# A change to a kernel

A Trainium2 kernel in raw Bass. Each change is traced through the code before it is run; then its result is given, and at the end why.

## The inputs

From the reference program:

~~~python
kernel_name = 'mk_prb_d1_jaxref_r4_4a2708'
_drawn_inputs = setup_inputs
def setup_inputs(seed: int=0):
    np.random.seed(seed)
    _w = jnp.asarray
    def _L0_attn_setup():
        import jax, jax.numpy as jnp
        import numpy as np
        B, S, D_MODEL, H, D = (2, 512, 256, 16, 64)
        SCALE = 1.0 / float(np.sqrt(D))
        def _rope(t, c, s):
            d2 = t.shape[-1] // 2
            t1, t2 = (t[..., :d2], t[..., d2:])
            return jnp.concatenate([t1 * c - t2 * s, t1 * s + t2 * c], axis=-1)
        key = jax.random.key(seed)
        ks = jax.random.split(key, 5)
        x = jax.random.normal(ks[0], (B, S, D_MODEL), jnp.float32)
        qkv_w = jax.random.normal(ks[1], (3 * H * D, D_MODEL), jnp.float32) * 0.02
        out_w = jax.random.normal(ks[2], (D_MODEL, H * D), jnp.float32) * 0.02
        bias_p = jax.random.uniform(ks[3], (H, 1, 1), jnp.float32) * 2.0
        bias_a = jax.random.uniform(ks[4], (H, 1, 1), jnp.float32)
        rope_freqs = 10000.0 ** (-jnp.arange(D // 2, dtype=jnp.float32) / (D // 2))
        return {'x': x, 'qkv_w': qkv_w, 'out_w': out_w, 'bias_p': bias_p, 'bias_a': bias_a, 'rope_freqs': rope_freqs}
    _L0_attn_in = _L0_attn_setup()
    def _L0_ffn_setup():
        import jax, jax.numpy as jnp
        import numpy as np
        key = jax.random.key(seed)
        k1, k2, k3, k4 = jax.random.split(key, 4)
        B, T, M = (4, 512, 256)
        E, F = (16, 1024)
        x = jax.random.normal(k1, (B, T, M), dtype=jnp.float32) * 0.02
        Wg = jax.random.normal(k2, (M, E), dtype=jnp.float32) * 0.02
        w1 = jax.random.normal(k3, (E, M, F), dtype=jnp.float32) * 0.02
        w2 = jax.random.normal(k4, (E, F, M), dtype=jnp.float32) * 0.02
        return {'x': x, 'Wg': Wg, 'w1': w1, 'w2': w2}
    _L0_ffn_in = _L0_ffn_setup()
    _d = {'L0_attn_x': _L0_attn_in['x'], 'L0_attn_qkv_w': _L0_attn_in['qkv_w'], 'L0_attn_out_w': _L0_attn_in['out_w'], 'L0_attn_bias_p': _L0_attn_in['bias_p'], 'L0_attn_bias_a': _L0_attn_in['bias_a'], 'L0_attn_rope_freqs': _L0_attn_in['rope_freqs'], 'L0_ffn_Wg': _L0_ffn_in['Wg'], 'L0_ffn_w1': _L0_ffn_in['w1'], 'L0_ffn_w2': _L0_ffn_in['w2']}
    _x0 = _d['L0_attn_x']
    _d['L0_attn_x'] = jax.random.normal(jax.random.fold_in(jax.random.key(seed), 1), (8, 512, 256), dtype=_x0.dtype)
    del _x0
    return _d
def setup_inputs(seed=0):
    import zlib
    import numpy as np
    out = dict(_drawn_inputs(seed))
    spreads = {}
    factors = {'L0_attn_rope_freqs': 64.0,
     'L0_ffn_Wg': 3.836,
     'L0_ffn_w1': 4.492,
     'L0_ffn_w2': 3.725,
     'L0_attn_bias_p': 2.733,
     'L0_attn_bias_a': 3.211}
    for name, (base, spread) in spreads.items():
        noise = np.random.default_rng([zlib.crc32(name.encode()), seed]).standard_normal(out[name].shape)
        drawn = base * np.exp(spread * noise) if base else spread * noise
        out[name] = jnp.asarray(drawn.astype(out[name].dtype))
    for name, factor in factors.items():
        out[name] = (out[name] * factor).astype(out[name].dtype)
    return out
~~~

## The kernel

This version passes the check below. Parts that the changes do not touch are left out, as marked.

~~~python
import math
from contextlib import ExitStack
import concourse.bass as bass
from concourse import mybir
F32 = mybir.dt.float32
F16 = mybir.dt.float16
I32 = mybir.dt.int32
U32 = mybir.dt.uint32
ALU = mybir.AluOpType
ACT = mybir.ActivationFunctionType
AX_X = mybir.AxisListType.X
P = 128
BANK = 512
NB, S, M = 8, 512, 256
H, D = 16, 64
E, F, C = 16, 1024, 256
TOK = NB * S
NT = TOK // P
TPB = S // P
KT = M // P
NG, HG = 4, 4
SW = S + (TPB - 1) * P
# ... lines 23 to 31 left out
def dve_linker(dve, sem):
    count = [0]
    def link(ins, now=True):
        count[0] += 1
        ins.then_inc(sem, 1)
        if now:
            dve.wait_ge(sem, count[0])
    return link
# ... lines 40 to 48 left out
def layer(nc, x, qkv_w, out_w, bias_p, bias_a, rope_freqs, wg, w1, w2, out):
# ... lines 50 to 55 left out
    with ExitStack() as whole:
        def keep(name, shape, dt=F32):
            return whole.enter_context(nc.sbuf_tensor(name, shape, dt))
        def sem(name):
            return whole.enter_context(nc.semaphore(name))
# ... lines 61 to 63 left out
        trig = keep("trig", [P, 3, S])
        scale = keep("scale", [P, 2])
        inverse = keep("inverse", [P, 2])
        score_scale = keep("score_scale", [P, 1])
        y_scale = keep("y_scale", [P, 1])
        coef = keep("coef", [P, H])
        slope = keep("slope", [P, H])
        strips = keep("strips", [P, H, SW])
        xcur = keep("xcur", [P, 2, KT, S], F16)
        x_loaded = sem("x_loaded")
        o_sb, o_stored = sem("o_sb"), [sem(f"o_stored{r}") for r in range(2)]
        with ExitStack() as early:
            raw = early.enter_context(nc.sbuf_tensor("raw", [P, 2, 2, 2048], F32))
            xa = early.enter_context(nc.sbuf_tensor("xa", [P, NT, M], F32))
            ones = early.enter_context(nc.sbuf_tensor("ones", [P, P], F32))
# ... lines 79 to 95 stand in the diff
        block = whole.enter_context(nc.Block())
        @block.sync
        def _(sp):
            prepare_on["sync"](sp)
# ... lines 100 to 125 left out
def load_expert(eng, raw, w, w1, w2, e, r, loaded):
    if w == 0:
        eng.dma_start(raw[:, r, 0, :].rearrange("p (k f) -> p k f", k=KT),
                      w1[e].rearrange("(k p) f -> p k f", p=P)).then_inc(loaded, 16)
    else:
        eng.dma_start(raw[:, r, 1, :].rearrange("p (t m) -> p t m", m=M),
# ... lines 132 to 145 stand in the diff
    flat = raw[:].rearrange("p r w n -> p (r w n)")
    wraw = flat[:, 0:3 * H * D * M // P].rearrange("p (t m) -> p t m", m=M)
    wo_raw = flat[:, 3 * H * D * M // P:].rearrange("p (t n) -> p t n", n=H * D)
    junk = strips[:, H - 3:H, :].rearrange("p h s -> p (h s)")[:, 0:2048]
# ... lines 150 to 154 left out
    before = sb("before", [P, P], F16)
# ... lines 156 to 166 left out
    ang = sb("ang", [P, S])
    turns = sb("turns", [P, S])
# ... lines 169 to 178 stand in the diff
    psg = ctx.enter_context(nc.psum_tensor("psg", [P, 2, BANK], F32))
    bank_of = [psx[0][:, 0, :], psx[0][:, 1, :], psx[1][:, 0, :], psx[1][:, 1, :], psw[0][:], psw[1][:]]
# ... lines 181 to 187 stand in the diff
    xn_ready, xn_act, xn_pool = sem("xn_ready"), sem("xn_act"), sem("xn_pool")
    xt_ps, xt_hi, xt_lo, xt_32 = sem("xt_ps"), sem("xt_hi"), sem("xt_lo"), sem("xt_32")
    w_ps, w_hi = sem("w_ps"), sem("w_hi")
    wg_padded, logits_t, logits_sb, logits_ready = sem("wg_padded"), sem("logits_t"), sem("logits_sb"), sem("logits_ready")
    shifted, exps = sem("shifted"), sem("exps")
    onehot_ready, counted, counts_sb, located = sem("onehot_ready"), sem("counted"), sem("counts_sb"), sem("located")
    placed, gate_ready = sem("placed"), sem("gate_ready")
    ang_ready, sin_ready, cos_squared = sem("ang_ready"), sem("sin_ready"), sem("cos_squared")
    slope_ready = sem("slope_ready")
    routes_stored = sem("routes_stored")
    zero_ready, slots_zeroed = sem("zero_ready"), sem("slots_zeroed")
    NW = 3 * H * D // P * KT // 4
    NWO = H * D // P // 2
    ORDER = [k * (NW // KT) + 2 * third + c for third in range(3) for k in range(KT) for c in range(2)] + list(range(NW, NW + NWO))
    logits = psg[:].rearrange("p a (t e) -> p (a t) e", e=EP)[:, :, 0:E]
# ... lines 203 to 208 stand in the diff
        for b in range(NB):
            load_x(b)
        for b in range(NB):
            sp.wait_ge(xt_lo, b + 1)
            sp.dma_start(xt_dram[b], xth[:, b % 2].rearrange("p h k s -> p (h k s)")).then_inc(xt_stored[b % 2], 16)
            if b in WEIGHTS_BEHIND[0:3]:
                q = WEIGHTS_BEHIND.index(b)
                third = wraw[:, 8 * q:8 * q + 8, :]
                sp.dma_start(third, qkv_w[q * H * D:(q + 1) * H * D].rearrange("(t p) m -> p t m", p=P)).then_inc(ld_w[q], 16)
            elif b == WEIGHTS_BEHIND[3]:
                sp.dma_start(wo_raw, out_w.rearrange("(t p) n -> p t n", p=P)).then_inc(ld_w[3], 16)
        for r in range(2):
            sp.wait_ge(xt_stored[r], 16 * (NB // 2))
        for r in range(2):
# ... lines 223 to 233 stand in the diff
        nc.gpsimd.iota(iota_e[:], pattern=[[0, NT], [1, E]], base=0, channel_multiplier=0).then_inc(dist_ready, 1)
        nc.gpsimd.iota(pos[:], pattern=[[1, S]], base=0, channel_multiplier=0).then_inc(dist_ready, 1)
        nc.gpsimd.memset(ident[:], 0.0).then_inc(pool_chain, 1)
        nc.gpsimd.memset(onesh[:], 1.0).then_inc(pool_chain, 1)
        nc.gpsimd.memset(ones[:], 1.0).then_inc(pool_chain, 1)
        pool.wait_ge(pool_chain, 3)
        nc.gpsimd.affine_select(out=ident[:], in_=ident[:], compare_op=ALU.not_equal, fill=1.0, base=0,
                                pattern=[[-1, P]], channel_multiplier=1).then_inc(const_ready, 1)
        nc.gpsimd.affine_select(out=before[:], in_=onesh[:], compare_op=ALU.is_gt, fill=0.0, base=0,
                                pattern=[[1, P]], channel_multiplier=-1).then_inc(const_ready, 1)
        nc.gpsimd.memset(zeros[:], 0.0).then_inc(zero_ready, 1)
# ... lines 245 to 261 stand in the diff
                nc.gpsimd.tensor_scalar(xa[:, t, :], xa[:, t, :], moments[:, t, 0:1], sd[:, 1, t:t + 1],
                                        ALU.subtract, ALU.mult).then_inc(xn_pool, 1)
            if g < 2:
                pool.wait_ge(zero_ready, 1)
# ... lines 266 to 274 stand in the diff
            nc.scalar.activation(sin, cos, ACT.Sin).then_inc(sin_ready, 1)
        elif step == 1:
            nc.scalar.activation(nsin, cos, ACT.Sin, scale=-1.0).then_inc(sin_ready, 1)
        else:
            act.wait_ge(sin_ready, 2)
            nc.scalar.activation(cos, cos, ACT.Sin, scale=0.5).then_inc(sin_ready, 1)
    def cosines(dve):
        dve.wait_ge(sin_ready, 3)
        nc.vector.tensor_tensor(cos, cos, cos, ALU.mult).then_inc(cos_squared, 1)
        dve.wait_ge(cos_squared, 1)
        nc.vector.tensor_scalar(cos, cos, -2.0, 1.0, ALU.mult, ALU.add)
    def logs(act, heads):
        act.wait_ge(dist_cast, 1)
        act.wait_ge(slope_ready, 1)
        for h in heads:
            nc.scalar.activation(strips[:, h, :], strips[:, 0, :], ACT.Ln, bias=1.0,
                                 scale=slope[:, h:h + 1]).then_inc(ln_ready, 1)
    def on_scalar(act):
        def deviations(g):
            act.wait_ge(var_ready, g + 1)
            tiles = slice(g * GT, (g + 1) * GT)
# ... lines 296 to 302 stand in the diff
        def keep_logits(b):
            act.wait_ge(logits_t, b + 1)
# ... lines 305 to 313 left out
        act.dma_start(wg_sb[:, :, 0:E], wg.rearrange("(k p) e -> p k e", p=P)).then_inc(ld_wg, 16)
        act.dma_start(slope[:], bias_a.rearrange("h a b -> (a b) h").to_broadcast([P, H])).then_inc(ld_small, 16)
        act.dma_start(raw_p[:], bias_p.rearrange("h a b -> (a b) h").to_broadcast([P, H])).then_inc(ld_small, 16)
# ... lines 317 to 338 left out
        logs(act, range(1, 4))
        act.wait_ge(scale_ready, 1)
        for i in range(NW + NWO):
            act.wait_ge(w_ps, i + 1)
            which = 0 if i < NW else 1
# ... lines 344 to 351 stand in the diff
            for b in range(g * NB // GROUPS, (g + 1) * NB // GROUPS):
                dve.wait_ge(ld_x[b], 16)
                for t in range(b * TPB, (b + 1) * TPB):
                    last = nc.vector.bn_stats(stats[:, t, :], xa[:, t, :])
            link(last)
            for t in range(g * GT, (g + 1) * GT):
                last = nc.vector.bn_aggr(moments[:, t, :], stats[:, t, :])
            last.then_inc(var_ready, 1)
        def normalise(g):
# ... lines 361 to 363 left out
            link(nc.vector.reciprocal(a, y))
            link(nc.vector.scalar_tensor_tensor(out=b, in0=moments[:, tiles, 1], scalar=eps[:, 0:1], in1=a, op0=ALU.add, op1=ALU.mult))
            link(nc.vector.tensor_tensor(c, y, b, ALU.add))
            link(nc.vector.tensor_scalar(c, c, 0.5, None, ALU.mult))
# ... lines 368 to 374 stand in the diff
        def distances():
            dve.wait_ge(dist_ready, 1)
            link(nc.vector.tensor_scalar(strips[:, 2, :].bitcast(I32), strips[:, 0, :].bitcast(I32), 15, None, ALU.bitwise_and), now=False)
            link(nc.vector.tensor_copy(strips[:, 1, :], strips[:, 0, :].bitcast(I32)))
            nc.vector.tensor_scalar(later_tiles[:], strips[:, 2, :].bitcast(I32), 0, None, ALU.is_equal).then_inc(mod_ready, 1)
            nc.vector.scalar_tensor_tensor(out=strips[:, 0, :], in0=strips[:, 1, :], scalar=-1.0, in1=strips[:, 1, :],
                                           op0=ALU.mult, op1=ALU.max).then_inc(dist_cast, 1)
# ... lines 382 to 385 left out
        def angles():
            dve.wait_ge(ld_small, 16 * 6)
# ... lines 388 to 394 left out
        def transposed_low(b):
            dve.wait_ge(xt_hi, b + 1)
            nc.vector.tensor_tensor(xth[:, b % 2, 1], psx[b % 2][:], xth[:, b % 2, 0], ALU.subtract).then_inc(xt_lo, 1)
        def quarter(v, h):
            return v[:, h * GT:(h + 1) * GT]
        def spread_quarter(v):
            return v.unsqueeze(2).to_broadcast([P, GT, E])
# ... lines 402 to 408 stand in the diff
            link(nc.vector.tensor_tensor(eq, eq, low, ALU.mult))
            link(nc.vector.tensor_reduce(first, eq, AX_X, ALU.min))
            nc.vector.tensor_tensor(quarter(onehot_t, h), low, spread_quarter(first), ALU.is_equal).then_inc(onehot_ready, 1)
            link(nc.vector.tensor_scalar(quarter(col[:, 5, :], h), first, float(C), float(E * C), ALU.mult, ALU.add), now=False)
# ... lines 413 to 415 left out
        def place(h):
# ... lines 417 to 424 stand in the diff
        nc.vector.memset(eps[:], EPS)
        distances()
        lanes_below()
        statistics(0)
# ... lines 429 to 434 stand in the diff
                hot(g - 2)
# ... lines 436 to 445 left out
        keep_counts(2)
# ... lines 447 to 453 stand in the diff
        link(nc.vector.tensor_copy(n2[:, 1:2], psg[:, 0, E + 3:E + 4]))
# ... lines 455 to 460 stand in the diff
            for (o, v), (h, _) in zip(weight_views(wt[1], wot[1], bank_of[i % 6], ORDER[i], NW), weight_views(wt[0], wot[0], bank_of[i % 6], ORDER[i], NW)):
                last = nc.vector.scalar_tensor_tensor(out=o, in0=v, scalar=scale[:, which:which + 1], in1=h,
                                                      op0=ALU.mult, op1=ALU.subtract)
# ... lines 464 to 491 stand in the diff
                                               xa[:, b * TPB + t, k * P:(k + 1) * P], ident[:])
            last.then_inc(xt_ps, 1)
        def logits_of(b):
# ... lines 495 to 497 left out
            for k in range(KT):
                for t in range(TPB):
                    last = nc.tensor.matmul(psw[0][EP * t:EP * t + EP, 0:P], wg_sb[:, k, :], xt32[:, b % 2, k, t * P:(t + 1) * P],
                                            start=(k == 0), stop=(k == KT - 1), tile_position=(0, EP * t))
            last.then_inc(logits_t, 1)
        def turn_logits(b):
            pe.wait_ge(logits_sb, b + 1)
            at = b % 4 * P
            nc.tensor.transpose(psg[:, b // 4, at:at + P], turned_logits[:, b % 2], ident[:]).then_inc(logits_ready, 1)
        def places(h):
# ... lines 508 to 517 left out
            for c in range(h + 1):
                later = SW - S + (h - c) * P
                last = nc.tensor.matmul(psw[1][:, P:2 * P], counts[:, c], later_tiles[:, later:later + P], start=False, stop=(c == h))
            last.then_inc(located, 1)
        def turn_weight(i):
# ... lines 523 to 528 left out
            for q in range(4):
# ... lines 530 to 535 left out
                last = nc.tensor.transpose(bank_of[i % 6][:, q * P:(q + 1) * P], src, ident[:])
# ... lines 537 to 554 left out
        places(3)
        for i in range(3, NW + NWO):
# ... lines 557 to 563 stand in the diff
        k = 2 * (i - nw)
        return [(wo[:, k:k + 2, :], bank.rearrange("p (k n) -> p k n", k=2))]
    per = nw // KT
    k, c = i // per, i % per * BANK
    if c >= 2 * H * D:
        return [(w[:, k, c:c + BANK], bank)]
    found = []
    for g in range(2):
        a = c + g * HG * D
        for f in range(2):
            found.append((w[:, k, a + f * P:a + (f + 1) * P].rearrange("p (h j) -> p h j", h=HG),
# ... lines 575 to 584 stand in the diff
    n_rows, n_hid, n_dt = 2 * CT * M, 4 * FT * C, 4 * KT * C
    rows = xa_flat[:, 0:n_rows].rearrange("p (r t m) -> p r t m", r=2, t=CT)
    eo = xa_flat[:, n_rows:2 * n_rows].rearrange("p (r t m) -> p r t m", r=2, t=CT)
    at = 4 * n_rows
    dt = xa_half[:, at:at + n_dt].rearrange("p (r a k c) -> p r a k c", r=2, a=2, k=KT)
# ... lines 590 to 594 left out
    scale = sb("scale_e", [P, 2, 2])
    inverse = sb("inverse_e", [P, 2])
# ... lines 597 to 599 left out
    psh = [ctx.enter_context(nc.psum_tensor(f"psh{i}", [P, BANK], F32)) for i in range(4)]
    psd = ctx.enter_context(nc.psum_tensor("psd", [P, KT, C], F32))
    psn = ctx.enter_context(nc.psum_tensor("psn_e", [P, BANK], F32))
    pso = [ctx.enter_context(nc.psum_tensor(f"pso{i}", [P, CT, M], F32)) for i in (1, 0)][::-1]
# ... lines 604 to 617 left out
    def there(e):
        return not isinstance(e, int) or 0 <= e < E
# ... lines 620 to 622 left out
    def on_sync(sp):
        def load(n, r):
            e = 2 * n + r
            first = isinstance(e, int) and e < 2
            if not first:
                sp.wait_ge(w1_lo, 2 * e - 2)
                load_expert(sp, raw, 0, w1, w2, e, r, ld_w[r][0])
                sp.wait_ge(d_ps, e - 1)
            if isinstance(e, int) and e == 0:
                sp.wait_ge(scattered, 16 * NT)
            sp.dma_start(rows[:, r], rows_v[e]).then_inc(ld_rows[r], 16)
# ... lines 634 to 639 stand in the diff
    def on_gpsimd(pool):
        def store(n, r):
            e = 2 * n + r
            pool.wait_ge(o_sb, e + 1)
            pool.dma_start(eo_v[e], eo[:, r]).then_inc(o_stored[r], 16)
        over_experts(store)
    def on_scalar(act):
        def w2_high(n, r, half):
# ... lines 648 to 652 left out
            nc.scalar.activation(whi[:, r, 1, cols], raw[:, r, 1, cols], ACT.Copy, scale=scale[:, r, 1:2]).then_inc(w2_hi, 1)
# ... lines 654 to 664 left out
        def squares(n, r):
            e = 2 * n + r
            wait(act, n2_ready, e - 1)
            for w in range(2):
                act.wait_ge(ld_w[r][w], 16 * n + 16)
                wait(act, sq_done, 2 * e + w)
                nc.scalar.activation(junk[:], raw[:, r, w, :], ACT.Square, accum_out=wsq[:, r, w:w + 1]).then_inc(sq_done, 1)
# ... lines 672 to 678 stand in the diff
            act.wait_ge(o_ps, e + 1)
            wait(act, o_stored[r], 16 * n)
            nc.scalar.activation(eo[:, r], pso[r][:], ACT.Copy, scale=un[:, r, 0:1]).then_inc(o_sb, 1)
        def one(n, r):
            e = 2 * n + r
            for q in range(4):
                if there(e):
                    hidden(n, r, q)
                if q < 2 and there(e + 1):
                    w2_high(n + r, 1 - r, q)
# ... lines 689 to 703 stand in the diff
        squares(0, 1)
        over_experts(one, lead=1)
    def on_vector(dve):
        def scales(n, r):
            e = 2 * n + r
            c = [0]
            def link(ins):
                c[0] += 1
                ins.then_inc(scaling, 1)
                dve.wait_ge(scaling, e * SCALING + c[0])
# ... lines 714 to 717 left out
            wait(dve, o_sb, e - 1)
# ... lines 719 to 734 left out
        def rows_low(n, r):
            dve.wait_ge(d_hi, 2 * n + r + 1)
            nc.vector.tensor_tensor(dt[:, r, 1], psd[:], dt[:, r, 0], ALU.subtract).then_inc(d_lo, 1)
        def hidden_low(n, r, q):
            dve.wait_ge(h_hi, 4 * (2 * n + r) + q + 1)
            nc.vector.scalar_tensor_tensor(out=hid[:, r, 1, 2 * q:2 * q + 2, :], in0=psh[q][:].rearrange("p (f c) -> p f c", f=2), scalar=0.0,
                                           in1=hid[:, r, 0, 2 * q:2 * q + 2, :], op0=ALU.max, op1=ALU.subtract).then_inc(h_lo, 1)
        def one(n, r):
            e = 2 * n + r
            nxt = (n + r, 1 - r)
# ... lines 745 to 747 left out
            for q in range(4):
                if there(e):
                    hidden_low(n, r, q)
                if q == 1 and there(e + 1):
                    weight_low(*nxt, 0, 0)
            before_rows = isinstance(e, int) and e < 0
            if there(e + 1) and not before_rows:
# ... lines 755 to 765 stand in the diff
        PARTS = ((0, 0), (0, 1), (1, 0))
        split = (whi, wlo)
        def turn_rows(n, r):
            e = 2 * n + r
            pe.wait_ge(ld_rows[r], 16 * n + 16)
            wait(pe, d_lo, e)
            for k in range(KT):
                for t in range(CT):
                    last = nc.tensor.transpose(psd[:, k, t * P:(t + 1) * P], rows[:, r, t, k * P:(k + 1) * P], ident[:])
            last.then_inc(d_ps, 1)
# ... lines 776 to 780 left out
        def hidden(n, r):
# ... lines 782 to 784 left out
            for q in range(4):
                wait(pe, h_lo, 4 * e + q - 3)
                for f in range(2):
                    m = 0
                    for k in range(KT):
                        for a, b in PARTS:
                            fc = k * F + (2 * q + f) * P
                            last = nc.tensor.matmul(psh[q][:, f * C:(f + 1) * C], split[a][:, r, 0, fc:fc + P],
# ... lines 793 to 795 left out
        def rows_out(n, r):
            e = 2 * n + r
            pe.wait_ge(w2_lo, 2 * e + 2)
            wait(pe, o_sb, e - 1)
            for t in range(CT):
                m = 0
                for f in range(FT):
                    if t == 0 and f % 2 == 0:
                        pe.wait_ge(h_lo, 4 * e + f // 2 + 1)
                    for a, b in PARTS:
                        last = nc.tensor.matmul(pso[r][:, t, :], hid[:, r, a, f, t * P:(t + 1) * P],
                                                split[b][:, r, 1, f * M:(f + 1) * M], start=(m == 0), stop=(m == 3 * FT - 1))
                        m += 1
            last.then_inc(o_ps, 1)
        def one(n, r):
            e = 2 * n + r
            if there(e):
                hidden(n, r)
            before_rows = isinstance(e, int) and e < 0
            if before_rows:
                norms(0, r)
            if there(e + 1):
                turn_rows(n + r, 1 - r)
            if there(e):
                rows_out(n, r)
            if there(e + 2) and not before_rows:
                norms(n + 1, r)
        over_experts(one, lead=1)
    return {"sync": on_sync, "gpsimd": on_gpsimd, "scalar": on_scalar, "vector": on_vector, "tensor": on_tensor}
def attention(nc, sem, ctx, x, out, xt_dram, xcur, x_loaded, o_sb, o_stored, expert_dram, source_dram, gate_dram, ident,
              wt, wot, trig, score_scale, y_scale, strips):
    def sb(name, shape, dt=F32):
        return ctx.enter_context(nc.sbuf_tensor(name, shape, dt))
# ... lines 829 to 848 left out
    gate = sb("gate_now", [P, TPB])
# ... lines 850 to 852 left out
    ps_s = [ctx.enter_context(nc.psum_tensor(f"ps_s{i}", [P, BANK], F32)) for i in range(HG)]
    ps_t = ctx.enter_context(nc.psum_tensor("ps_t", [P, 2, BANK], F32))
    ps_o = ctx.enter_context(nc.psum_tensor("ps_o", [P, BANK], F32))
    ps_x = ctx.enter_context(nc.psum_tensor("ps_x", [P, BANK], F32))
# ... lines 857 to 863 stand in the diff
    residual_loaded, y_stored = sem("residual_loaded"), sem("y_stored")
# ... lines 865 to 876 left out
    filled, x_free = sem("filled"), sem("x_free")
# ... lines 878 to 880 left out
    shifted, sums_scaled = sem("max_shifted"), sem("sums_scaled")
# ... lines 882 to 886 left out
    def fills_before(b, l):
        n = 2 * FILLS + PAIRS * b + l
        n = n - (min(max(l - 6, 0), 2) if b == 0 else 2)
        if b == NB - 1:
            n -= sum(m // 8 >= 2 and m % 8 < FILLS for m in range(l))
        return n
# ... lines 893 to 908 left out
    def on_sync(sp):
# ... lines 910 to 945 left out
    def on_gpsimd(pool):
# ... lines 947 to 951 left out
        def rotate(F, w, fills):
            pool.wait_ge(x_free, fills)
            if w and F >= 2:
                pool.wait_ge(multiplied, F - 1)
            pool.wait_ge(parts_lo, 2 * F + w)
            p = prods1 if (F, w) == (1, 1) else prods
            nc.gpsimd.tensor_tensor(rot[:], p[:, 0:2, :], p[:, 2:4, :], ALU.add).then_inc(rotated, 1)
        def low(F, w):
# ... lines 960 to 974 left out
        def gather(b, half):
            pool.wait_ge(routes_loaded, 32 * b + 32)
            wait(pool, combined, 2 * b + half - 1)
            for i in range(2 * half, 2 * half + 2):
                nc.gpsimd.indirect_dma_start(
                    got[:, i, :], None, expert_dram[:, :],
                    bass.IndirectOffsetOnAxis(ap=source[:, i:i + 1], axis=0),
                    bounds_check=E * C - 1, oob_is_err=False).then_inc(gathered[half], 16)
        def combine(b, half):
# ... lines 984 to 986 left out
            nc.gpsimd.tensor_tensor(got[:, two, :], got[:, two, :], gate[:, two].unsqueeze(2).to_broadcast([P, 2, M]), ALU.mult).then_inc(weighted, 1)
            pool.wait_ge(weighted, 2 * b + half + 1)
            nc.gpsimd.tensor_tensor(res[:, two, :], res[:, two, :], got[:, two, :], ALU.add).then_inc(combined, 1)
        def group(b, j):
            g = NG * b + j
            F = ahead(b, j)
            prob_low(4 * g)
            if g == 0:
                rotate(1, 1, FIRST_FILLS.index((1, "qk", 3)) + 1)
                combine(0, 0)
# ... lines 997 to 1003 stand in the diff
                multiply(F, fills_before(b, 8 * j) + 5)
            if F:
                low(F, 0)
# ... lines 1007 to 1031 left out
    def on_scalar(act):
# ... lines 1033 to 1063 left out
        def exponentials(n, u):
# ... lines 1065 to 1265 left out
    def on_tensor(pe):
# ... lines 1267 to 1315 left out
        def scores(n, t):
            F = n // TPB
# ... lines 1318 to 1389 left out
        for i, (F, what, k) in enumerate(FIRST_FILLS[:BEFORE_SCORES]):
# ... lines 1391 to 1426 left out
~~~

## The check

Each version is built for the chip and then run in the instruction-level simulator with its race detector on. The run must end, and the outputs must be finite and agree with the reference within bounds. A version can fail by a data race, a semaphore race, a deadlock, NaN or inf, wrong values, a read of memory that it has not written, or a refusal by the build. The simulator fills memory that was never written with NaN and refuses most reads of bytes that still belong to an earlier tile.

## Change 1, to the kernel above

~~~diff
--- before.py
+++ after.py
@@ -79,17 +79,19 @@
             scatter_to = early.enter_context(nc.sbuf_tensor("scatter_to", [P, NT], U32))
             gather_from = early.enter_context(nc.sbuf_tensor("gather_from", [P, NT], U32))
             gate = early.enter_context(nc.sbuf_tensor("gate", [P, NT], F32))
+            gate_parts = early.enter_context(nc.sbuf_tensor("gate_parts", [P, NT, E], F32))
+            col = early.enter_context(nc.sbuf_tensor("col", [P, 8, NT], F32))
             scattered, w_lo, coef_ready, ln_ready = sem("scattered"), sem("w_lo"), sem("coef_ready"), sem("ln_ready")
             ld_we = [[sem(f"ld_w{w + 1}_{r}") for w in range(2)] for r in range(2)]
             with ExitStack() as first:
                 prepare_on = prepare(nc, sem, first, x_tiles, qkv_w, out_w, bias_p, bias_a, rope_freqs, wg, w1, w2, xt_dram,
                                      slots_dram, source_dram, gate_dram, ident, ones, wt, wot, trig, scale, inverse,
-                                     score_scale, y_scale, coef, slope, strips, raw, xa, scatter_to, gather_from, gate,
+                                     score_scale, y_scale, coef, slope, strips, raw, xa, scatter_to, gather_from, gate, gate_parts, col,
                                      scattered, ld_we, w_lo, coef_ready, ln_ready)
             with ExitStack() as second:
                 experts_on = experts(nc, sem, second, w1, w2, slots_dram, expert_dram, ident, ones, raw, xa, scatter_to, scattered,
                                      ld_we, xt_dram, xcur, x_loaded, o_sb, o_stored, strips, coef, coef_ready, ln_ready, prepare_on["sines"], prepare_on["cosines"], prepare_on["logs"],
-                                     prepare_on["routes"])
+                                     prepare_on["routes"], prepare_on["store_routes"], prepare_on["exponentials"], prepare_on["gates"])
         with ExitStack() as third:
             attention_on = attention(nc, sem, third, x, out, xt_dram, xcur, x_loaded, o_sb, o_stored, expert_dram, source_dram,
                                      gate_dram, ident, wt, wot, trig, score_scale, y_scale, strips)
@@ -132,14 +134,13 @@
                       w2[e].rearrange("(t p) m -> p t m", p=P)).then_inc(loaded, 16)
 def prepare(nc, sem, ctx, x_tiles, qkv_w, out_w, bias_p, bias_a, rope_freqs, wg, w1, w2, xt_dram, slots_dram,
             source_dram, gate_dram, ident, ones, wt, wot, trig, scale, inverse, score_scale, y_scale, coef,
-            slope, strips, raw, xa, scatter_to, gather_from, gate, scattered, ld_we, w_lo, coef_ready, ln_ready):
+            slope, strips, raw, xa, scatter_to, gather_from, gate, gate_parts, col, scattered, ld_we, w_lo, coef_ready, ln_ready):
     GROUPS = 4
     GT = NT // GROUPS
-    BY_SCALAR, BY_POOL = (3, 5), (6, 7)
-    BY_VECTOR = (0, 1, 2, 4)
+    BY_SCALAR, BY_VECTOR, BY_POOL = (3, 5), (0, 1, 2, 4), (6, 7)
+    LAST_BY_SCALAR, LAST_BY_VECTOR = (3, 5, 7), (0, 1, 2, 4, 6)
     EP = 32
     WEIGHTS_BEHIND = (0, 2, 4, 5)
-    EARLY = 6
     nsin, cos, sin = (trig[:, i, :] for i in range(3))
     def sb(name, shape, dt=F32):
         return ctx.enter_context(nc.sbuf_tensor(name, shape, dt))
@@ -169,10 +170,9 @@
     turned_logits = sb("turned_logits", [P, 2, P])
     iota_e = sb("iota_e", [P, NT, E], I32)
     lanes = sb("lanes", [P, NT, E])
-    rt = sb("rt", [P, 3, NT, E])
+    rt = sb("rt", [P, NT, E])
     onehot = sb("onehot", [P, NT * E], F16)
     counts = sb("counts", [P, GROUPS, P], F16)
-    col = sb("col", [P, 8, NT])
     raw_p = sb("raw_p", [P, H])
     psx = [ctx.enter_context(nc.psum_tensor(f"psx{i}", [P, KT, S], F32)) for i in range(2)]
     psw = [ctx.enter_context(nc.psum_tensor(f"psw{i}", [P, BANK], F32)) for i in range(2)]
@@ -181,7 +181,7 @@
     ld_small, ld_wg, ld_w = sem("ld_small"), sem("ld_wg"), [sem(f"ld_w{i}") for i in range(4)]
     ld_x = [sem(f"ld_x{b}") for b in range(NB)]
     xt_stored = [sem(f"xt_stored{r}") for r in range(2)]
-    const_ready, chain, pool_chain = sem("const_ready"), sem("chain_a"), sem("pool_chain_a")
+    const_ready, chain, gate_chain, pool_chain = sem("const_ready"), sem("chain_a"), sem("gate_chain"), sem("pool_chain_a")
     dist_ready, mod_ready, dist_cast = sem("dist_ready"), sem("mod_ready"), sem("dist_cast")
     sq_done, n2_ready, scale_ready = sem("sq_done"), sem("n2_ready"), sem("scale_ready")
     var_ready, sd_ready, rstd_ready = sem("var_ready"), sem("sd_ready"), sem("rstd_ready")
@@ -203,6 +203,12 @@
     onehot_t = onehot[:].rearrange("p (t e) -> p t e", e=E)
     def spread(v):
         return v.unsqueeze(2).to_broadcast([P, NT, E])
+    def normalised_by_vector(g):
+        return len(BY_VECTOR) * (g + 1) + (g == GROUPS - 1)
+    def normalised_by_scalar(g):
+        return len(BY_SCALAR) * (g + 1) + (g == GROUPS - 1)
+    def normalised_by_pool(g):
+        return len(BY_POOL) * min(g + 1, GROUPS - 1)
     def on_sync(sp):
         def load_x(b):
             sp.dma_start(xa[:, b * TPB:(b + 1) * TPB, :], x_tiles[:, b * TPB:(b + 1) * TPB, :]).then_inc(ld_x[b], 16)
@@ -223,11 +229,22 @@
             for w in range(2):
                 sp.wait_ge(w_ps, (NW + NWO) // 4 * (2 * r + w + 1))
                 load_expert(sp, raw, w, w1, w2, r, r, ld_we[r][w])
+    def store_routes(sp):
         sp.wait_ge(gate_ready, 1)
         sp.dma_start(source_dram.rearrange("b p t -> p b t"), gather_from[:].rearrange("p (b t) -> p b t", b=NB)).then_inc(routes_stored, 16)
         sp.dma_start(gate_dram.rearrange("b p t -> p b t"), gate[:].rearrange("p (b t) -> p b t", b=NB)).then_inc(routes_stored, 16)
     def routes_are_stored(sp):
         sp.wait_ge(routes_stored, 32)
+    def gate_exponentials(act):
+        act.wait_ge(shifted, 1)
+        nc.scalar.activation(gate_parts[:], gate_parts[:], ACT.Exp).then_inc(exps, 1)
+    def gates(dve):
+        link = dve_linker(dve, gate_chain)
+        dve.wait_ge(exps, 1)
+        link(nc.vector.tensor_reduce(col[:, 1, :], gate_parts[:], AX_X, ALU.add))
+        link(nc.vector.reciprocal(col[:, 2, :], col[:, 1, :]))
+        link(nc.vector.tensor_scalar(col[:, 6, :], col[:, 6, :], -1.0, 1.0, ALU.mult, ALU.add))
+        nc.vector.tensor_tensor(gate[:], col[:, 6, :], col[:, 2, :], ALU.mult).then_inc(gate_ready, 1)
     def on_gpsimd(pool):
         nc.gpsimd.iota(strips[:, 0, :].bitcast(I32), pattern=[[1, SW]], base=-(SW - S), channel_multiplier=-1).then_inc(dist_ready, 1)
         nc.gpsimd.memset(wg_sb[:, :, E:EP], 0.0).then_inc(wg_padded, 1)
@@ -245,17 +262,14 @@
         pool.wait_ge(mod_ready, 1)
         nc.gpsimd.affine_select(out=later_tiles[:], in_=later_tiles[:], compare_op=ALU.is_gt, fill=0.0, base=-(SW - S),
                                 pattern=[[1, SW]], channel_multiplier=-1).then_inc(const_ready, 1)
-        def scatter_group(g, first, last):
+        def scatter_group(g):
             pool.wait_ge(placed, g + 1)
-            pool.wait_ge(xn_ready, (g + 1) * len(BY_VECTOR))
-            pool.wait_ge(xn_act, (g + 1) * len(BY_SCALAR))
-            pool.wait_ge(xn_pool, (g + 1) * len(BY_POOL))
-            for t in range(g * GT + first, g * GT + last):
+            pool.wait_ge(xn_ready, normalised_by_vector(g))
+            pool.wait_ge(xn_act, normalised_by_scalar(g))
+            pool.wait_ge(xn_pool, normalised_by_pool(g))
+            for t in range(g * GT, (g + 1) * GT):
                 scatter(nc, slots_dram, scatter_to, xa, t).then_inc(scattered, 16)
-        for g in range(GROUPS):
-            if g == GROUPS - 1:
-                pool.wait_ge(slots_zeroed, 64)
-                scatter_group(0, 0, EARLY)
+        for g in range(GROUPS - 1):
             pool.wait_ge(rstd_ready, g + 1)
             for i in BY_POOL:
                 t = g * GT + i
@@ -266,9 +280,9 @@
                 for i in range(2 * g, 2 * g + 2):
                     rows = slots_dram[i * 1024:(i + 1) * 1024, :].rearrange("(p r) m -> p r m", p=P)
                     pool.dma_start(rows, zeros[:].unsqueeze(1).to_broadcast([P, 8, M])).then_inc(slots_zeroed, 16)
-        scatter_group(0, EARLY, GT)
-        for g in range(1, GROUPS):
-            scatter_group(g, 0, GT)
+        pool.wait_ge(slots_zeroed, 64)
+        for g in range(GROUPS):
+            scatter_group(g)
     def sines(act, step):
         act.wait_ge(ang_ready, 1)
         if step == 0:
@@ -296,7 +310,7 @@
             nc.scalar.activation(sd[:, 0, tiles], moments[:, tiles, 1], ACT.Sqrt, bias=eps[:, 0:1]).then_inc(sd_ready, 1)
         def normalise(g):
             act.wait_ge(rstd_ready, g + 1)
-            for i in BY_SCALAR:
+            for i in (LAST_BY_SCALAR if g == GROUPS - 1 else BY_SCALAR):
                 t = g * GT + i
                 nc.scalar.activation(xa[:, t, :], xa[:, t, :], ACT.Identity, bias=shift[:, t:t + 1],
                                      scale=sd[:, 1, t:t + 1]).then_inc(xn_act, 1)
@@ -344,8 +358,6 @@
             for o, v in weight_views(wt[0], wot[0], bank_of[i % 6], ORDER[i], NW):
                 last = nc.scalar.activation(o, v, ACT.Copy, scale=scale[:, which:which + 1])
             last.then_inc(w_hi, 1)
-        act.wait_ge(shifted, 1)
-        nc.scalar.activation(rt[:, 2], rt[:, 1], ACT.Exp).then_inc(exps, 1)
     def on_vector(dve):
         link = dve_linker(dve, chain)
         def statistics(g):
@@ -368,7 +380,7 @@
             link(nc.vector.reciprocal(a, c))
             nc.vector.scalar_tensor_tensor(out=shift[:, tiles], in0=moments[:, tiles, 0], scalar=-1.0, in1=a, op0=ALU.mult,
                                            op1=ALU.mult).then_inc(rstd_ready, 1)
-            for i in BY_VECTOR:
+            for i in (LAST_BY_VECTOR if g == GROUPS - 1 else BY_VECTOR):
                 t = g * GT + i
                 nc.vector.tensor_scalar(xa[:, t, :], xa[:, t, :], moments[:, t, 0:1], sd[:, 1, t:t + 1],
                                         ALU.subtract, ALU.mult).then_inc(xn_ready, 1)
@@ -402,7 +414,7 @@
         def hot(h):
             dve.wait_ge(logits_ready, (h + 1) * NB // GROUPS)
             dve.wait_ge(dist_ready, 3)
-            values, eq, low = quarter(logits, h), quarter(rt[:, 0], h), quarter(lanes, h)
+            values, eq, low = quarter(logits, h), quarter(rt[:], h), quarter(lanes, h)
             top, first = quarter(col[:, 0, :], h), quarter(col[:, 3, :], h)
             link(nc.vector.tensor_reduce(top, values, AX_X, ALU.max))
             link(nc.vector.tensor_tensor(eq, values, spread_quarter(top), ALU.is_equal))
@@ -417,8 +429,8 @@
             dve.wait_ge(located, h + 1)
             found = psw[1][:, P:2 * P].rearrange("p (t e) -> p t e", e=E)
             at, over, to = quarter(col[:, 4, :], h), quarter(col[:, 6, :], h), quarter(col[:, 7, :], h)
-            link(nc.vector.tensor_tensor(quarter(rt[:, 0], h), found, quarter(onehot_t, h), ALU.mult))
-            link(nc.vector.tensor_reduce(at, quarter(rt[:, 0], h), AX_X, ALU.add))
+            link(nc.vector.tensor_tensor(quarter(rt[:], h), found, quarter(onehot_t, h), ALU.mult))
+            link(nc.vector.tensor_reduce(at, quarter(rt[:], h), AX_X, ALU.add))
             link(nc.vector.tensor_scalar(over, at, float(C), None, ALU.is_ge))
             link(nc.vector.scalar_tensor_tensor(out=to, in0=over, scalar=float(2 * E * C), in1=at, op0=ALU.mult, op1=ALU.add))
             nc.vector.tensor_tensor(quarter(scatter_to, h), to, quarter(col[:, 5, :], h), ALU.add).then_inc(placed, 1)
@@ -429,6 +441,8 @@
         normalise(0)
         dve.wait_ge(ld_small, 16 * 6)
         nc.vector.tensor_scalar(slope[:], slope[:], 0.01, None, ALU.max).then_inc(slope_ready, 1)
+        link(nc.vector.tensor_scalar(coef[:], raw_p[:], 0.01, None, ALU.max))
+        link(nc.vector.tensor_scalar(coef[:], coef[:], -float(D) ** 0.5, None, ALU.mult), now=False)
         for g in range(1, GROUPS):
             statistics(g)
             if g >= 2:
@@ -447,7 +461,7 @@
         place(2)
         transposed_low(NB - 1)
         hot(3)
-        nc.vector.tensor_tensor(rt[:, 1], logits, spread(col[:, 0, :]), ALU.subtract).then_inc(shifted, 1)
+        nc.vector.tensor_tensor(gate_parts[:], logits, spread(col[:, 0, :]), ALU.subtract).then_inc(shifted, 1)
         keep_counts(3)
         dve.wait_ge(n2_ready, 1)
         link(nc.vector.tensor_reduce(n2[:, 0:1], psg[:, 0, E:E + 3], AX_X, ALU.add))
@@ -455,6 +469,10 @@
         power_of_two(link, nc, n2[:], expo[:], scale[:], inverse[:])
         nc.vector.tensor_tensor(score_scale[:], inverse[:, 0:1], inverse[:, 0:1], ALU.mult).then_inc(scale_ready, 1)
         place(3)
+        dve.wait_ge(scale_ready, 1)
+        link(nc.vector.tensor_scalar(score_scale[:], score_scale[:], -float(D) ** -0.5, None, ALU.mult), now=False)
+        link(nc.vector.tensor_tensor(y_scale[:], inverse[:, 0:1], inverse[:, 1:2], ALU.mult), now=False)
+        nc.vector.tensor_scalar(coef[:], coef[:], scale[:, 0:1], scale[:, 0:1], ALU.mult, ALU.mult).then_inc(coef_ready, 1)
         for i in range(NW + NWO):
             dve.wait_ge(w_hi, i + 1)
             which = 0 if i < NW else 1
@@ -464,28 +482,19 @@
             last.then_inc(w_lo, 1)
         reduce_angles(TWO_PI_PARTS)
         nc.vector.tensor_scalar(cos, ang[:], PI_BELOW, -PI_BELOW, ALU.min, ALU.max).then_inc(ang_ready, 1)
-        dve.wait_ge(exps, 1)
-        link(nc.vector.tensor_reduce(col[:, 1, :], rt[:, 2], AX_X, ALU.add))
-        link(nc.vector.reciprocal(col[:, 2, :], col[:, 1, :]))
         link(nc.vector.scalar_tensor_tensor(out=gather_from[:], in0=col[:, 4, :], scalar=float(C - 1), in1=col[:, 5, :], op0=ALU.min, op1=ALU.add))
-        link(nc.vector.tensor_scalar(col[:, 6, :], col[:, 6, :], -1.0, 1.0, ALU.mult, ALU.add))
-        nc.vector.tensor_tensor(gate[:], col[:, 6, :], col[:, 2, :], ALU.mult).then_inc(gate_ready, 1)
-        dve.wait_ge(ld_small, 16 * 6)
-        dve.wait_ge(scale_ready, 1)
-        link(nc.vector.tensor_scalar(score_scale[:], score_scale[:], -float(D) ** -0.5, None, ALU.mult))
-        link(nc.vector.tensor_tensor(y_scale[:], inverse[:, 0:1], inverse[:, 1:2], ALU.mult))
-        link(nc.vector.tensor_scalar(coef[:], raw_p[:], 0.01, None, ALU.max))
-        link(nc.vector.tensor_scalar(coef[:], coef[:], -float(D) ** 0.5, None, ALU.mult))
-        nc.vector.tensor_scalar(coef[:], coef[:], scale[:, 0:1], scale[:, 0:1], ALU.mult, ALU.mult).then_inc(coef_ready, 1)
     def on_tensor(pe):
         def turned(b):
             if b >= 2:
                 pe.wait_ge(xt_lo, b - 1)
             g, second = b // 2, b % 2
-            pe.wait_ge(xn_ready, len(BY_VECTOR) * g + (len(BY_VECTOR) if second else 3))
-            pe.wait_ge(xn_act, len(BY_SCALAR) * g + 1 + second)
-            if second:
-                pe.wait_ge(xn_pool, len(BY_POOL) * (g + 1))
+            if not second:
+                pe.wait_ge(xn_ready, len(BY_VECTOR) * g + 3)
+                pe.wait_ge(xn_act, len(BY_SCALAR) * g + 1)
+            else:
+                pe.wait_ge(xn_ready, normalised_by_vector(g))
+                pe.wait_ge(xn_act, normalised_by_scalar(g))
+                pe.wait_ge(xn_pool, normalised_by_pool(g))
             for k in range(KT):
                 for t in range(TPB):
                     last = nc.tensor.transpose(psx[b % 2][:, k, t * P:(t + 1) * P],
@@ -557,7 +566,8 @@
             turn_weight(i)
         pe.wait_ge(w_lo, NW + NWO)
         pe.wait_ge(shifted, 1)
-    return {"sync": on_sync, "routes": routes_are_stored, "gpsimd": on_gpsimd, "scalar": on_scalar, "sines": sines, "cosines": cosines, "logs": logs,
+    return {"sync": on_sync, "routes": routes_are_stored, "store_routes": store_routes,
+            "exponentials": gate_exponentials, "gates": gates, "gpsimd": on_gpsimd, "scalar": on_scalar, "sines": sines, "cosines": cosines, "logs": logs,
             "vector": on_vector, "tensor": on_tensor}
 def weight_views(w, wo, bank, i, nw):
     if i >= nw:
@@ -575,10 +585,12 @@
                           bank[:, g * HG * D:(g + 1) * HG * D].rearrange("p (h f j) -> p h f j", h=HG, f=2)[:, :, f, :]))
     return found
 def experts(nc, sem, ctx, w1, w2, slots_dram, expert_dram, ident, ones, raw, xa, scatter_to, scattered, ld_w, xt_dram, xcur,
-            x_loaded, o_sb, o_stored, strips, coef, coef_ready, ln_ready, sines, cosines, logs, routes_are_stored):
+            x_loaded, o_sb, o_stored, strips, coef, coef_ready, ln_ready, sines, cosines, logs, routes_are_stored,
+            store_routes, gate_exponentials, gates):
     FT = F // P
     CT = C // P
     SCALING = 10
+    AFTER_GATES = 7
     def sb(name, shape, dt=F32):
         return ctx.enter_context(nc.sbuf_tensor(name, shape, dt))
     xa_flat, xa_half = xa[:].rearrange("p t m -> p (t m)"), xa[:].rearrange("p t m -> p (t m)").bitcast(F16)
@@ -634,6 +646,8 @@
             if not first:
                 sp.wait_ge(w2_lo, 2 * e - 2)
                 load_expert(sp, raw, 1, w1, w2, e, r, ld_w[r][1])
+            if e == AFTER_GATES:
+                store_routes(sp)
         over_experts(load)
         routes_are_stored(sp)
         sp.dma_start(xcur[:].rearrange("p h k s -> p (h k s)"), xt_dram[0]).then_inc(x_loaded, 16)
@@ -672,7 +686,7 @@
         def biases(e):
             act.wait_ge(coef_ready, 1)
             h = (e + 1) % H
-            act.wait_ge(ln_ready, min(7 + e, H))
+            act.wait_ge(ln_ready, e + 1)
             nc.scalar.activation(strips[:, h, :], strips[:, h, :], ACT.Copy, scale=coef[:, h:h + 1])
         def rows_out(n, r):
             e = 2 * n + r
@@ -689,15 +703,18 @@
             before_rows = isinstance(e, int) and e < 0
             if there(e + 1):
                 rows_high(n + r, 1 - r)
-            if isinstance(e, int) and e == -1:
-                logs(act, range(4, 7))
+            if e == -1:
+                gate_exponentials(act)
             if there(e + 2) and not before_rows:
                 squares(n + 1, r)
             if there(e):
-                if e < H - 6:
-                    logs(act, ((7 + e) % H,))
-                elif e < H - 3:
-                    sines(act, e - H + 6)
+                if e < H - 3:
+                    logs(act, ((4 + e) % H,))
+                elif e == H - 3:
+                    sines(act, 0)
+                elif e == H - 2:
+                    sines(act, 1)
+                    sines(act, 2)
                 biases(e)
                 rows_out(n, r)
         squares(0, 0)
@@ -755,11 +772,13 @@
                 rows_low(*nxt)
             if there(e + 1):
                 weight_low(*nxt, 0, 1)
+                if before_rows:
+                    rows_low(*nxt)
                 weight_low(*nxt, 1, 0)
                 weight_low(*nxt, 1, 1)
-            if there(e + 1) and before_rows:
-                rows_low(*nxt)
-            if e == H - 2:
+            if e == 1:
+                gates(dve)
+            if e == H - 1:
                 cosines(dve)
         over_experts(one, lead=1)
     def on_tensor(pe):
@@ -857,7 +876,7 @@
     FIRST_FILLS = [(0, "qk", 0), (0, "qk", 1), (0, "qk", 2), (0, "qk", 3), (1, "qk", 0), (1, "qk", 1), (0, "v", 0),
                    (0, "v", 1), (1, "v", 0), (1, "v", 1), (1, "qk", 2), (1, "qk", 3)]
     BEFORE_SCORES = 7
-    POSITIONS = (("qk", 0), ("qk", 1), ("v", 0), ("v", 1), ("qk", 2), ("qk", 3), ("y", 0), ("y", 1))
+    POSITIONS = (("qk", 0), ("v", 0), ("qk", 1), ("v", 1), ("qk", 2), ("qk", 3), ("y", 0), ("y", 1))
     spare = [ps_t[:, 0, :], ps_t[:, 1, :], ps_x[:]]
     first_banks = [p[:] for p in ps_s] + [spare[i % 3] for i in range(len(FIRST_FILLS) - HG)]
     chain = sem("chain_c")
@@ -997,7 +1016,7 @@
                 low(1, 1)
                 combine(0, 1)
             if F:
-                rotate(F, 0, fills_before(b, 8 * j) + 2)
+                rotate(F, 0, fills_before(b, 8 * j) + 3)
             context_lo(2 * g - 1)
             prob_low(4 * g + 1)
             if F:
~~~

### Trace

1. The diff, in order.
   - `layer`: `gate_parts` [P,32,16] F32 (2048 B) and `col` [P,8,32] (1024 B) move into the `early` scope; new callbacks go to `experts`.
   - `prepare`: `rt` shrinks to one plane; `gate_chain` is added; `LAST_BY_*` tuples and `normalised_by_*` counts appear.
   - `store_routes`, `gate_exponentials` and `gates` are split out. Pool loses group 3 and its `EARLY` scatters.
   - The coefficient, `score_scale` and `y_scale` operations move earlier on VectorE; `turned` gets new counts.
   - `experts`: `store_routes` at e == 7, exponentials at e == -1, `gates` at e == 1, rescheduled `logs`/`sines`/`cosines`, new `ln_ready` counts, `rows_low` earlier at the start.
   - `attention`: `POSITIONS` swaps entries 1 and 2; the rotate wait goes from +2 to +3.

2. Space. `rt` loses 4096 B and `col` leaves `first`, while `early` gains 3072 B, so prepare shrinks by 2048 B. The expert phase grows by 3072 B. Its complete total cannot be formed because declarations are left out. The visible large parts are `strips` 57344, `raw` 32768 and `xa` 32768, with `rows`, `eo` and `dt` inside `xa`. Nothing printed puts it near the limit.

3. Does every group-3 tile still get normalised exactly once? VectorE takes 0,1,2,4,6 and ScalarE takes 3,5,7: eight tiles. Totals are `xn_ready` 3·4+5 = 17, `xn_act` 3·2+3 = 9 and `xn_pool` 3·2 = 6. The helpers at g=3 give 17, 9 and min(4,3)·2 = 6. At g=0 they give 4, 2, 2.

4. `turned(b)`: b=0 waits 3 and 1, covering tiles 0,1,2 and 3. b=6 waits 15 and 7, reaching the same four positions of group 3. b=7 waits 17, 9, 6. Each wait reaches its producers.

5. Scatters. Zeroing runs for g=0 and 1: four DMAs, 64 increments, and `pool.wait_ge(slots_zeroed, 64)` precedes every scatter. Each group waits `placed` g+1, and 32 scatters give 16·NT. The load of `rows` still has `sp.wait_ge(scattered, 16 * NT)`, so `xa` is not overwritten under a scatter.

6. Moved coefficient work. `raw_p` is read after `dve.wait_ge(ld_small, 16 * 6)`. The second `coef` write uses `now=False`, but many later linked waits cover its chain count before the final multiplication. `scale`, `inverse` and `score_scale` precede `scale_ready`, which is waited for again after `place(3)`. The final `coef` write increments `coef_ready`, which `biases` awaits.

7. Removed waits: does ScalarE enter the experts too early without `act.wait_ge(shifted, 1)`? Its weight loop follows `act.wait_ge(scale_ready, 1)`, and VectorE increments `scale_ready` after `shifted`. The dropped wait was implied. SP also loses its prepare-time wait on `gate_ready`, but the first rows load waits for all scatters, which depend on the earlier transposes and logits.

8. Does the shorter `rt` put a live tile under an expert buffer? `onehot`, `counts` and `raw_p` move down relative to `second`; `ang` and `turns`, declared before `rt`, keep their relative offsets. `place(3)` reads `onehot_t` on VectorE before the weight loop. The bank-reuse waits for that loop are left out, so this ordering is only partly visible.

9. Gates. `gate_parts` is written by the subtraction with `shifted`, rewritten in place by ScalarE with `exps`, and reduced after `dve.wait_ge(exps, 1)`. `col` planes 1, 2 and 6 are linked through `gate_chain`. Planes 4 and 5 survive for `gather_from`, issued before `gates`. At load e=7, SP waits `gate_ready`; its earlier `w1_lo` 12 wait means VectorE is past e=1. `routes_are_stored` still waits for 32.

10. Bias logs. Prepare supplies heads 1–3. e=0 logs 4, e=11 logs 15 and e=12 logs 0, for 16 increments. `biases(0)` needs count 1 for head 1, `biases(7)` count 8 for head 8, and `biases(15)` count 16 for head 0. Head 0 is overwritten only after all its uses as input. The Trainium skill's page on PSUM calls ScalarE's queue strict FIFO, and its increments occur in sequence.

11. Start-up order: can the earlier `rows_low` stall a needed producer? At e=-1 it waits `d_hi` 1. PE's `turn_rows` for expert 0 waits for `ld_rows` and a trivial `d_lo` 0; neither needs `weight_low(0,1,0)`. Some `norms` and scaling waits are left out, but no cycle appears in the printed chain.

12. Trigonometry. Sines run at e=13 (one) and e=14 (two), making `sin_ready` 3; step 2 waits for 2 before overwriting `cos`. VectorE waits for 3 at e=15. The final `tensor_scalar(cos, cos, -2.0, 1.0...)` has no increment, and it is now the last vector operation of the experts. Previously expert 15's `h_lo` increments came after it. Does attention read `cos` without another ordering point? The Trainium skill's VectorE page warns that the drain does not make a same-engine read after write safe. Attention's vector code and the phase joins are left out, so neither a missing nor a covering wait is shown. This remains a real risk.

13. Attention. qk0, v0, qk1 occupy positions 0, 1, 2, so +3 covers qk1 just as +2 did before. qk2 and qk3 remain at 4 and 5, so `multiply(...+5)` still covers qk2. Pool now waits one fill longer before `context_lo(2g-1)` and `prob_low(4g+1)`. A cycle could close if PE or VectorE required either before fill 2 is written and read; their order is left out. `FIRST_FILLS` is unchanged.

14. Weighing. The visible counts, ownership changes and delayed gate chain agree. The riskiest access is the first attention read of `cos`: a data race would be the first suspicion, with a Pool/PE cycle after it. For the moved gate data, `dve.wait_ge(exps, 1)` and `sp.wait_ge(gate_ready, 1)` close the new reads. No printed line establishes a failure, so a pass is the narrow forecast.

Verdict before the run: it passes the check (chance of passing: 57 in 100).

### Result

The version failed with a data race.

~~~text
RaceCondition: Single-core race (core 0)
READ(trig) without proper synchronization with prior op WRITE(trig) which is DVE instruction #562, but this READ is only synchronized with DVE instructions through #561.
Prior Instruction I-6355 : DVE TensorScalarPtr wait:S[cos_squared]>=1 out=[dt.float32@trig_set+512:[[1536, 128], [1, 512]]] in=[dt.float32@trig_set+512:[[1536, 128], [1, 512]], -2, 1] op0=AluOpType.mult reverse0=False op1=AluOpType.add reverse1=False apply_transpose=False is_tensor_scalar_addr=False is_scalar_tensor_tensor=False is_tensor_tensor_scan=False negate_second_output=False 
Current Instruction I-6358 : DVE TensorTensor wait:S[filled]>=1 out=[dt.float32@prob_set:[[3072, 128], [1, 1024]]] in=[dt.float32@ps_s0_set:[[512, 128], [0, 2], [1, 512]], dt.float32@trig_set+512:[[1536, 128], [1, 1024]]] op=AluOpType.mult  update:S[x_free]++1
~~~

## Trying a fix

Step 12 found this fault. Writer I-6355 is the closing `tensor_scalar` of `cosines`, DVE #562; reader I-6358 waits only `filled` >= 1 and is synchronised through #561. The repair can signal that write's completion and wait for it: `cos_squared` reaching 2 does both inside `cosines`, before any attention read.

~~~diff
--- before.py
+++ after.py
@@ -297,5 +297,6 @@
         nc.vector.tensor_tensor(cos, cos, cos, ALU.mult).then_inc(cos_squared, 1)
         dve.wait_ge(cos_squared, 1)
-        nc.vector.tensor_scalar(cos, cos, -2.0, 1.0, ALU.mult, ALU.add)
+        nc.vector.tensor_scalar(cos, cos, -2.0, 1.0, ALU.mult, ALU.add).then_inc(cos_squared, 1)
+        dve.wait_ge(cos_squared, 2)
     def logs(act, heads):
         act.wait_ge(dist_cast, 1)
~~~

`cosines` runs once, at e == H - 1: the square brings `cos_squared` to 1 and the final write to 2, which VectorE awaits before it goes on. The second increment follows the wait for 1, so that wait stays safe. No tile is added, and the new wait depends only on the instruction before it, so no cycle arises. What remains is a second fault in attention, such as the changed Pool and PE order, hidden behind this stop. Chance of passing: 85 in 100.

The patched version passed the check.

The run confirms that counting the closing `cos` write and waiting for it clears the reported race, and no second fault showed; the patched version was not run on a chip. The patch cures the fault and takes back no part of the change. It gives up only the overlap of that write with VectorE's next instructions. The wait for `cos_squared` at 2 could instead stand before attention's first `trig` read, if the semaphore were handed over.

## Why change 1 failed

The deciding rule comes from the message and the VectorE page: program order on one engine does not make a read after write safe. Before the change, `cosines(dve)` ran at `e == H - 2`, and the `h_lo` increments of expert 15 followed it; they reach `rows_out` on TensorE, and likely reached attention from there. Harm on a chip is unclear and not run: the page measured stale reads back to back, while here the reader also waits for a fill, which probably lets the write finish.

The trace in hindsight. Step 12 had the right write, the right move and the right rule, but left the matter as "a real risk", and step 14 forecast a pass because "No printed line establishes a failure". That assumed some ordering point in attention.

The printed code leaned against one, though attention's vector lines are left out; the message settles that nothing covers the write before this read. With semaphores alone, an instruction without an increment can be covered only by a later VectorE increment that is waited for. The diff removed the cover that the old placement had and added no replacement; `attention` is not even handed `cos_squared`. The suspicion should have decided the forecast.

Step 14's second suspicion, a Pool/PE cycle, did not occur: the patch leaves that rotate wait alone, and the patched version passed. The recounts in steps 3, 9, 10 and 13 hold.

To carry over. When a VectorE operation without an increment moves to the end of that engine's phase, list the later increments on VectorE that used to prove it done; if the move leaves none and no wait or explicit drain replaces them, expect a race with the next phase's reader, even on VectorE itself.
